# A change to a kernel

A Trainium2 kernel in raw Bass. Each change is traced through the code before it is run; then its result is given, and at the end why.

## The inputs

From the reference program:

~~~python
kernel_name = 'mk_seq_postln_d1_jaxref_r4_5f08f1'
~~~

The reference program's inputs, by name, type and shape:

~~~text
L0_attn_x: float32 [2, 2048, 256]
L0_attn_w_in: float32 [256, 1288]
L0_attn_conv_w: float32 [768, 4]
L0_attn_conv_b: float32 [768]
L0_attn_dt_bias: float32 [8]
L0_attn_a_log: float32 [8]
L0_attn_d_skip: float32 [8]
L0_attn_norm_w: float32 [512]
L0_attn_w_out: float32 [512, 256]
L0_attn_w_fc: float32 [256, 1024]
L0_attn_w_proj: float32 [1024, 256]
L0_ffn_w1_w: float32 [1024, 256]
L0_ffn_w1_s: float32 [1024]
L0_ffn_w2_w: float32 [1024, 256]
L0_ffn_w2_s: float32 [1024]
L0_ffn_h1_w: float32 [1024, 1024]
L0_ffn_h1_s: float32 [1024]
L0_ffn_h2_w: float32 [1024, 1024]
L0_ffn_h2_s: float32 [1024]
L0_ffn_w3_w: float32 [256, 1024]
L0_ffn_w3_s: float32 [256]
~~~

## The kernel

This version passes the check below. Parts that the changes do not touch are left out, as marked.

~~~python
from contextlib import ExitStack
import concourse.bass as bass
from concourse import mybir
# ... lines 4 to 9 stand in the diff
P = 128
TILE = 512
CH = TILE // P
D = 256
KD = D // P
INNER = 512
KI = INNER // P
HEADS = 8
HDIM = INNER // HEADS
# ... lines 19 to 22 left out
PROJ = 2 * INNER + 2 * P + HEADS
HID = 4 * D
KH = HID // P
EPS_OUT = 1.1920929e-07
# ... lines 27 to 32 stand in the diff
M_ACT = [f"fc{j}" for j in range(KH)]
FM_ACT = F_ACT[:7] + [n for c in range(CH) for n in (f"fc{c}", f"z{c}")] + M_ACT[CH:]
C_DVE = ["gb0"]
for _c in range(CH):
    C_DVE += [f"gb{_c + 1}"] * (_c < CH - 1) + [f"yT{_c - 1}"] * (_c > 0)
    C_DVE += [f"yoff{_c}", f"ydiag{_c}"] + [f"wo{_c - 1}"] * (_c > 0)
F_DVE = ["xnT0", "xnT1"]
TURN_XN = CH - 2
_at = C_DVE.index(f"wo{TURN_XN - 1}") + 1
CF_DVE = C_DVE[:_at] + F_DVE + C_DVE[_at:]
M_DVE = [f"yT{CH - 1}", f"wo{CH - 1}", "hT0", "hT1"]
FIRST = (F_ACT, F_DVE, F_DVE)
# ... lines 45 to 50 stand in the diff
NBA, NBD = 3 * KH, KD + KH
FFN_COLS = {"w1": (0, KD, HID), "w2": (KD * HID, KD, HID), "h1": (2 * KD * HID, KH, HID),
            "h2": ((2 * KD + KH) * HID, KH, HID), "w3": ((2 * KD + 2 * KH) * HID, KH, D)}
FFN_WORDS = (2 * KD + 2 * KH) * HID + KH * D
CHECKS = 4
class Where:
    def __init__(self, orders, i):
        self.orders = orders
        self.base = [0 if orders is FIRST else len(f) + len(o) * i for f, o in zip(FIRST, LOOP)]
        self.first = [0 if orders is FIRST else len(f) for f in FIRST]
    def act(self, name):
        return self.base[0] + self.orders[0].index(name)
    def dve(self, name):
        return self.base[1] + self.orders[1].index(name)
    def hi(self, name):
        return self.base[2] + self.orders[2].index(name)
    def act_bank(self, name):
        return (self.first[0] + self.orders[0].index(name)) % ACT_BANKS
    def dve_bank(self, name):
        return ACT_BANKS + (self.first[1] + self.orders[1].index(name)) % DVE_BANKS
def ge(eng, s, value):
    if not (isinstance(value, int) and value <= 0):
        eng.wait_ge(s, value)
def post_ln_block(nc, x, w_in, conv_w, conv_b, dt_bias, a_log, d_skip, norm_w, w_out, w_fc, w_proj,
# ... lines 75 to 82 left out
    with ctx:
        def sb(name, shape, dt=F32, into=ctx):
            return into.enter_context(nc.sbuf_tensor(name, shape, dt))
        def sem(name):
            return ctx.enter_context(nc.semaphore(name))
        class Steps:
            def __init__(self, eng, s, base):
                self.eng, self.s, self.base, self.n = eng, s, base, 0
            def mark(self, ins):
                self.n += 1
                ins.then_inc(self.s, 1)
                return self.n
            def wait(self, n):
                self.eng.wait_ge(self.s, self.base + n)
            def link(self, ins):
                self.wait(self.mark(ins))
        def layer_norm_stats(step, src, bn, mv, eps):
            for c in range(CH):
                step.mark(nc.vector.bn_stats(bn[:, c, :], src[:, c, :]))
            step.wait(step.n)
            tt, ts = nc.vector.tensor_tensor, nc.vector.tensor_scalar
            step.mark(tt(mv[:, 0, :], bn[:, :, 1], bn[:, :, 4], ALU.add))
            step.mark(tt(mv[:, 2, :], bn[:, :, 1], bn[:, :, 4], ALU.subtract))
            step.link(tt(mv[:, 1, :], bn[:, :, 2], bn[:, :, 5], ALU.add))
            step.mark(ts(mv[:, 0, :], mv[:, 0, :], 0.5, None, ALU.mult))
            step.mark(tt(mv[:, 2, :], mv[:, 2, :], mv[:, 2, :], ALU.mult))
            step.link(ts(mv[:, 1, :], mv[:, 1, :], 1.0 / D, eps, ALU.mult, ALU.add))
            return nc.vector.scalar_tensor_tensor(out=mv[:, 1, :], in0=mv[:, 2, :], scalar=0.25,
                                                  in1=mv[:, 1, :], op0=ALU.mult, op1=ALU.add)
# ... lines 112 to 114 left out
        banks = [ctx.enter_context(nc.psum_tensor(f"bank{i}", [P, 512], F32)) for i in range(8)]
        raw = nc.dram_tensor("ffn_raw", (P, FFN_WORDS), F32, kind="Internal").ap()
        x1_dram = nc.dram_tensor("x1_rows", (N, D), F32, kind="Internal").ap()
        ident, ones = sb("ident", [P, P]), sb("ones", [P, P])
# ... lines 119 to 126 left out
        s_masks = sem("masks_ready")
        s_stage = [sem(f"{n}_staged") for n in ("w_in", "w_out", "w_fc", "w_proj")]
        s_nw = sem("w_out_scaled")
        s_whi = sem("weight_hi_ready")
        s_wlo = sem("weight_lo_ready")
# ... lines 132 to 136 left out
        def load_ffn(sp, name, dst, s):
            at, k, n = FFN_COLS[name]
            sp.dma_start(dst[:].bitcast(F32), raw[:, at:at + k * n].rearrange("p (k n) -> p k n", k=k)).then_inc(s, 16)
        a_ctx = ctx.enter_context(ExitStack())
# ... lines 141 to 146 stand in the diff
        w_pj_hi, w_pj_lo = A("w_pj_hi", [P, KH, D], F32R), A("w_pj_lo", [P, KH, D], F32R)
        conv_w_sb, conv_b_sb = A("conv_w_sb", [P, MC, TAPS]), A("conv_b_sb", [P, MC])
        dt_bias_b, neg_a, dskip_b = A("dt_bias_b", [P, HEADS]), A("neg_a", [P, HEADS]), A("dskip_b", [P, HEADS])
        norm_w_sb, a_log_b = A("norm_w_sb", [P, KI]), A("a_log_b", [P, HEADS])
        x_res = A("x_res", [P, CH, D])
        junk = A("junk", [P, INNER])
        xn = A("xn", [P, CH, D])
        xnT_hi, xnT_lo = A("xnT_hi", [P, KD, TILE], F32R), A("xnT_lo", [P, KD, TILE], F32R)
        xp = A("xp", [P, MC, HALO + TILE])
# ... lines 156 to 173 stand in the diff
        MB = 3
        m_fc = A("m_fc", [P, 2, TILE])
        m_hi, m_lo = A("m_hi", [P, MB, TILE], F32R), A("m_lo", [P, MB, TILE], F32R)
        x1 = A("x1", [P, CH, D])
        chk = A("chk", [P, PIECE])
        st_bank = banks[5]
        pj_banks = banks[6:8]
        staged = [(xp[:].rearrange("p m n -> p (m n)")[:, 0:KD * PROJ], w_in_hi, w_in_lo, w_in),
# ... lines 182 to 189 left out
        s_ai = sem("act_item_ready")
        s_ad = sem("act_item_drained")
        s_di = sem("dve_item_ready")
        s_dd = sem("dve_item_drained")
        s_hi = sem("activation_hi_ready")
        s_dtl = sem("dt_log_ready")
        s_dtv = sem("dt_biased")
        s_a = sem("a_ready")
        s_cv = sem("conv_ready")
# ... lines 199 to 206 stand in the diff
        s_sup = sem("state_updated")
        s_y = sem("y_ready")
# ... lines 209 to 228 left out
        def m_split(eng, i, j):
            if j < CH:
# ... lines 231 to 237 stand in the diff
                def load_x(t, at):
                    ge(sp, s_xres, t)
                    sp.dma_start(x_in[:], rows(x, at)).then_inc(s_x, 16)
                def load_piece(i, at):
                    ge(sp, s_sum, CHECKS * i)
# ... lines 243 to 251 left out
                for (dst, hi, lo, src), s in zip(staged, s_stage):
                    sp.dma_start(dst.rearrange("p (k n) -> p k n", n=src.shape[1]),
                                 src.rearrange("(k p) n -> p k n", p=P)).then_inc(s, 16)
                    if s is s_stage[0]:
                        for dst, src in ((a_log_b, a_log.partition_broadcast(P)),
# ... lines 257 to 259 left out
                            sp.dma_start(dst[:], src).then_inc(s_params, 16)
                sp.wait_ge(s_wlo, len(staged))
# ... lines 262 to 274 left out
                for n, v in enumerate((s1, s2, sh1, sh2)):
                    sp.dma_start(scale[:, n, :], v).then_inc(s_par, 16)
                sp.wait_ge(s_raw, 16 * TILES)
                sp.wait_ge(s_ai, Where(LAST, TILES - 1).act("cums") + 1)
# ... lines 279 to 285 left out
            def _(pe):
# ... lines 287 to 293 left out
                def dve_item(w, name):
                    pe.wait_ge(s_dd, w.dve(name) + 1)
                    return banks[w.dve_bank(name)]
                def dve_drained(w, name):
                    pe.wait_ge(s_dd, w.dve(name) + 1 + DVE_BANKS)
                def turn_xn(w, t):
                    pe.wait_ge(s_xn, CH * t + CH)
                    for k in range(KD):
                        b = dve_item(w, f"xnT{k}")
                        for c in range(CH):
                            last = pe.transpose(b[:, c * P:(c + 1) * P], xn[:, c, k * P:(k + 1) * P], ident[:])
                        last.then_inc(s_di, 1)
                def xbc(w, m):
                    b = act_item(w, f"xbc{m}")
                    cols = slice(INNER + m * P, INNER + (m + 1) * P)
# ... lines 309 to 311 left out
                    last.then_inc(s_ai, 1)
                def dt_rows(w):
                    b = act_item(w, "dt")
                    dve_drained(w, "xnT1")
                    cols = slice(PROJ - HEADS, PROJ)
                    for k in range(KD):
                        last = three(b[0:HEADS, :], w_in_hi[:, k, cols], w_in_lo[:, k, cols],
                                     xnT_hi[:, k, :], xnT_lo[:, k, :], k == 0, k == KD - 1)
                    last.then_inc(s_ai, 1)
                def turn_dt(w, t):
                    pe.wait_ge(s_ad, w.act("dt") + 1 + ACT_BANKS)
                    pe.wait_ge(s_sup, CH * t + 1)
                    for c in range(CH):
                        last = pe.transpose(st_bank[:, c * P:(c + 1) * P], dtT[:, c * P:(c + 1) * P], ident[:])
                    last.then_inc(s_dtt, 1)
                def z_rows(w, c):
                    b = act_item(w, f"z{c}")
                    tok = slice(c * P, (c + 1) * P)
# ... lines 330 to 332 left out
                    last.then_inc(s_ai, 1)
                def sums_of_a(w, i):
                    b = act_item(w, "cums")
                    pe.wait_ge(s_a, i + 1)
                    for n, tri in enumerate((tri_le, tri_gt, ones)):
                        last = pe.matmul(b[:, n * CH * HEADS:(n + 1) * CH * HEADS], tri[:], a, start=True, stop=True)
                    last.then_inc(s_ai, 1)
                def pre(w, i, c):
                    tok = slice(c * P, (c + 1) * P)
                    b = act_item(w, f"xt{c}")
                    pe.wait_ge(s_xc, MC * i + MC)
                    for m in range(KI):
                        last = pe.transpose(b[:, m * P:(m + 1) * P], xc[:, m, tok], ident[:])
                    last.then_inc(s_ai, 1)
                    b = dve_item(w, f"gb{c}")
# ... lines 348 to 365 stand in the diff
                        last = pe.matmul(b[:, hs], E[:, c % 2, n, :], u[:, c % 2, hs], start=True, stop=True)
                    last.then_inc(s_di, 1)
                    pe.wait_ge(s_sup, CH * i + c + 1)
                    pe.matmul(st_bank[:], Bt[:, c % 2, :], ud[:, c % 2, :], start=True, stop=True).then_inc(s_si, 1)
                def turn_y(w, i, c):
                    b = dve_item(w, f"yT{c}")
                    pe.wait_ge(s_y, CH * i + c + 1)
                    for k in range(KI):
                        last = pe.transpose(b[:, k * P:(k + 1) * P], y[:, c % 2, k * P:(k + 1) * P], ident[:])
# ... lines 375 to 382 left out
                def turn_h(w, i):
                    for k in range(KD):
                        b = dve_item(w, f"hT{k}")
                        dve_drained(w, f"wo{CH - 1}")
                        for c in range(CH):
                            last = pe.transpose(b[:, c * P:(c + 1) * P], h[:, c, k * P:(k + 1) * P], ident[:])
                        last.then_inc(s_di, 1)
                def fc(w, i, j):
# ... lines 391 to 393 left out
                    cols = slice(j * P, (j + 1) * P)
# ... lines 395 to 397 left out
                    last.then_inc(s_ai, 1)
                def proj(w, i, j):
# ... lines 400 to 402 left out
                    for c in range(CH):
                        tok = slice(c * P, (c + 1) * P)
# ... lines 405 to 408 left out
                def iteration(w, i, more):
                    sums_of_a(w, i)
                    pre(w, i, 0)
                    for c in range(CH):
                        if c < CH - 1:
                            pre(w, i, c + 1)
# ... lines 415 to 419 left out
                        if more and c == TURN_XN:
                            turn_xn(w, i + 1)
                    if more:
# ... lines 423 to 425 left out
                    if more:
# ... lines 427 to 429 left out
                    if more:
                        xbc(w, 0)
                    if more:
                        xbc(w, 1)
                    turn_h(w, i)
                    if more:
                        xbc(w, 2)
                        xbc(w, 3)
                    for j in range(KH):
                        fc(w, i, j)
                        if j > 1:
# ... lines 441 to 446 stand in the diff
                pe.wait_ge(s_masks, MASKS)
                turn_xn(w, 0)
                pe.wait_ge(s_wlo, 1)
                dt_rows(w)
                for m in CONV_ORDER:
                    xbc(w, m)
                    if m == CONV_ORDER[0]:
# ... lines 454 to 459 stand in the diff
                iteration(Where(LAST, TILES - 1), TILES - 1, False)
            @block.scalar
            def _(act):
# ... lines 463 to 466 left out
                def item(w, name):
                    act.wait_ge(s_ai, w.act(name) + 1)
                    return banks[w.act_bank(name)]
                def hi_part(w, name, dst):
                    act.wait_ge(s_di, w.dve(name) + 1)
                    nc.scalar.activation(dst, banks[w.dve_bank(name)][:], ACT.Copy).then_inc(s_hi, 1)
# ... lines 473 to 482 left out
                def xbc(w, t, m):
                    b = item(w, f"xbc{m}")
                    if m == CONV_ORDER[0]:
                        ge(act, s_halo, t)
                    nc.scalar.activation(xp[:, m, HALO:], b[:], ACT.Copy).then_inc(s_ad, 1)
                def dt_copy(w):
                    b = item(w, "dt")
                    nc.scalar.activation(dtT[0:HEADS, :], b[0:HEADS, :], ACT.Copy).then_inc(s_ad, 1)
                def softplus(step, t):
                    act.wait_ge(s_dtv, t + 1)
                    step.link(nc.scalar.activation(ab_dt, v_dt, ACT.Abs))
                    step.link(nc.scalar.activation(e_dt, ab_dt, ACT.Exp, scale=-1.0))
                    nc.scalar.activation(ln_dt, e_dt, ACT.Ln, bias=eps[:, 2:3]).then_inc(s_dtl, 1)
                def z_silu(w, t, c):
                    b = item(w, f"z{c}")
                    if c == 0:
                        ge(act, s_y, CH * t)
# ... lines 500 to 505 left out
                def pre(w, i, c):
                    b = item(w, f"xt{c}")
                    if c >= 2:
                        act.wait_ge(s_u, 3 * (CH * i + c - 1))
                    nc.scalar.activation(xt[:, c % 2, :], b[:], ACT.Copy).then_inc(s_ad, 1)
                    for half, name in enumerate(("dlo", "dhi")):
                        b = item(w, f"{name}{c}")
                        if c >= 2:
# ... lines 514 to 519 stand in the diff
                                                   accum_out=ssy[:, c:c + 1]))
                    step.link(nc.scalar.activation(lny[:, c:c + 1], ssy[:, c:c + 1], ACT.Ln,
                                                   scale=1.0 / INNER, bias=eps[:, 1:2]))
# ... lines 523 to 525 left out
                def low_sum(i, n):
                    act.wait_ge(s_low, CHECKS * i + n + 1)
                    part = chk[:, n * LOW:(n + 1) * LOW]
                    nc.scalar.activation(part, part.bitcast(I32), ACT.Copy,
# ... lines 530 to 533 left out
                def h_rms(step, w):
                    act.wait_ge(s_dd, w.dve(f"wo{CH - 1}") + 1 + DVE_BANKS)
# ... lines 536 to 540 left out
                def fc(w, i, j):
# ... lines 542 to 551 left out
                    nc.scalar.activation(m_hi[:, j % MB, :], m, ACT.Copy).then_inc(s_mh, 1)
                def iteration(w, i, more):
# ... lines 554 to 557 left out
                    nc.scalar.activation(dec[:].rearrange("p n c -> p (n c)"), b[:, 0:3 * CH * HEADS],
                                         ACT.Exp).then_inc(s_ad, 1)
                    pre(w, i, 0)
                    for c in range(CH):
                        if c < CH - 1:
                            pre(w, i, c + 1)
# ... lines 564 to 568 left out
                        if more and c == 1:
                            x_rms(step, i + 1)
                        if more and c == TURN_XN:
                            xnT(w)
                    if more:
# ... lines 574 to 578 left out
                    if more:
# ... lines 580 to 584 left out
                    if more:
                        xbc(w, i + 1, 2)
                        xbc(w, i + 1, 3)
                    for j in range(KH):
                        fc(w, i, j)
                        if more and j < CH:
# ... lines 591 to 596 stand in the diff
                step = Steps(act, s_as, 0)
                act.preload_act_table_set(LOG_EXP)
                act.wait_ge(s_masks, MASKS)
                x_rms(step, 0)
                act.wait_ge(s_stage[0], 16)
                nc.scalar.activation(flat3(w_in_hi), staged[0][0], ACT.Copy).then_inc(s_whi, 1)
                w = Where(FIRST, 0)
                xnT(w)
                act.wait_ge(s_params, 96)
                nc.scalar.activation(neg_a[:], a_log_b[:], ACT.Exp).then_inc(s_nega, 1)
                act.wait_ge(s_wlo, 1)
                dt_copy(w)
                for j, m in enumerate(CONV_ORDER):
# ... lines 610 to 612 left out
                    if j % 2:
# ... lines 614 to 616 left out
                            act.wait_ge(s_nw, KI)
                        nc.scalar.activation(flat3(staged[n][1]), staged[n][0], ACT.Copy).then_inc(s_whi, 1)
                for c in range(CH):
# ... lines 620 to 625 stand in the diff
                    iteration(Where(LOOP, i), i, True)
                iteration(Where(LAST, TILES - 1), TILES - 1, False)
            @block.gpsimd
            def _(pool):
                pool.memset(ident[:], 0.0).then_inc(s_masks, 1)
                pool.memset(ones[:], 1.0).then_inc(s_masks, 1)
                for n, v in enumerate((EPS_OUT, EPS_GATE, 1.0, -0.5)):
                    pool.memset(eps[:, n:n + 1], v).then_inc(s_masks, 1)
                pool.memset(S[:, 0, :], 0.0).then_inc(s_masks, 1)
                pool.memset(dtT[:], 0.0).then_inc(s_masks, 1)
                pool.wait_ge(s_masks, 2)
                pool.affine_select(out=ident[:], in_=ident[:], compare_op=ALU.not_equal, fill=1.0, base=0,
                                   pattern=[[-1, P]], channel_multiplier=1).then_inc(s_masks, 1)
                pool.affine_select(out=tri_le[:], in_=ones[:], compare_op=ALU.is_ge, fill=0.0, base=0,
# ... lines 640 to 646 stand in the diff
                    pool.wait_ge(s_whi, n + 1)
# ... lines 648 to 660 stand in the diff
                                            ALU.pow).then_inc(s_rsv, 1)
                def iteration(w, i, more, first=False):
                    for c in range(CH):
                        b, o = c % 2, 1 - c % 2
                        hs = slice(c * HEADS, (c + 1) * HEADS)
# ... lines 666 to 668 left out
                        nc.gpsimd.tensor_tensor(heads(u[:, b, :]), heads(xt[:, b, :]), bc(dt[:, hs]),
                                                ALU.mult).then_inc(s_u, 1)
                        pool.wait_ge(s_u, 3 * (CH * i + c) + 1)
                        nc.gpsimd.tensor_tensor(heads(ud[:, b, :]), heads(u[:, b, :]), bc(dec[:, 1, hs]),
                                                ALU.mult).then_inc(s_u, 1)
                        if c >= 2:
                            pool.wait_ge(s_rsy, CH * i + c - 1)
                            pool.wait_ge(s_di, w.dve(f"yT{c - 2}") + 1)
                        nc.gpsimd.tensor_tensor(heads(y[:, b, :]), heads(xt[:, b, :]), bc(dskip_b[:]),
                                                ALU.mult).then_inc(s_u, 1)
# ... lines 679 to 686 stand in the diff
                        pool.wait_ge(s_mh, KH * i + j + 1)
# ... lines 688 to 701 stand in the diff
                iteration(Where(LAST, TILES - 1), TILES - 1, False)
            @block.vector
            def _(dve):
                dve.sem_inc(s_dd, DVE_BANKS)
                dve.sem_inc(s_sup, 1)
                dve.sem_inc(s_pjd, 1)
                heads = lambda ap: ap.rearrange("p (h d) -> p h d", h=HEADS)
# ... lines 709 to 715 stand in the diff
                def lo_part(w, name, hi, lo):
                    dve.wait_ge(s_hi, w.hi(name) + 1)
                    nc.vector.tensor_tensor(lo, banks[w.dve_bank(name)][:], hi.bitcast(F32),
                                            ALU.subtract).then_inc(s_dd, 1)
                def norm_x(t):
                    dve.wait_ge(s_rsx, t + 1)
                    for c in range(CH):
                        nc.vector.tensor_scalar(xn[:, c, :], x_in[:, c, :], rsx[:, c:c + 1], None,
                                                ALU.mult).then_inc(s_xn, 1)
# ... lines 725 to 727 left out
                def taps(step, w, t, ms):
                    marks = {}
                    for tap in range(TAPS):
                        for m in ms:
                            src = xp[:, m, tap:tap + TILE]
                            cw = conv_w_sb[:, m, tap:tap + 1]
                            if tap == 0:
                                dve.wait_ge(s_ad, w.act(f"xbc{m}") + 1 + ACT_BANKS)
                                marks[m] = step.mark(nc.vector.tensor_scalar(xc[:, m, :], src, cw, None, ALU.mult))
                                continue
                            step.wait(marks[m])
                            ins = nc.vector.scalar_tensor_tensor(out=xc[:, m, :], in0=src, scalar=cw,
                                                                 in1=xc[:, m, :], op0=ALU.mult, op1=ALU.add)
                            if tap == TAPS - 1:
                                ins.then_inc(s_cv, 1)
                            else:
                                marks[m] = step.mark(ins)
                def bias_dt(t):
                    dve.wait_ge(s_dtt, t + 1)
                    nc.vector.tensor_tensor(chunks(v_dt), st_bank[:].rearrange("p (c n) -> p c n", c=CH)[:, :, 0:HEADS], per_chunk(dt_bias_b[:]),
                                            ALU.add).then_inc(s_dtv, 1)
                def dt_and_a(step, t):
                    dve.wait_ge(s_dtl, t + 1)
                    step.link(nc.vector.tensor_scalar(c_dt, e_dt, 1.0, -1.0, ALU.add, ALU.add))
                    step.link(nc.vector.tensor_tensor(r_dt, e_dt, c_dt, ALU.subtract))
# ... lines 753 to 775 stand in the diff
                    dve.wait_ge(s_u, 3 * (CH * i + c) + 3)
                    nc.vector.tensor_tensor(heads(tmp[:]), heads(b[:]),
                                            dec[:, 0, hs].unsqueeze(2).broadcast_to([P, HEADS, HDIM]),
                                            ALU.mult).then_inc(s_dd, 1)
                    b = item(w, f"ydiag{c}")
                    step.link(nc.vector.tensor_tensor(yc, yc, b[:], ALU.add))
                    nc.vector.tensor_tensor(tmp[:], tmp[:], yc, ALU.add).then_inc(s_dd, 1)
# ... lines 783 to 785 left out
                    ins = nc.vector.tensor_tensor(o, o, st_bank[:], ALU.add)
                    if c < CH - 1:
                        ins.then_inc(s_sup, 1)
                    else:
                        step.link(ins)
                        nc.vector.tensor_tensor(o.bitcast(I32), o.bitcast(I32),
                                                keep[:, bass.ds(i, 1)].broadcast_to([P, INNER]),
                                                ALU.bitwise_and).then_inc(s_sup, 1)
                    dve.wait_ge(s_dd, w.dve(f"ydiag{c}") + 1 + DVE_BANKS)
                    nc.vector.tensor_tensor(yc, tmp[:], z_s[:, c, :], ALU.mult).then_inc(s_y, 1)
                def yT(w, c):
                    lo_part(w, f"yT{c}", flat3(yT_hi), flat3(yT_lo))
                def add_out(w, i, c):
# ... lines 799 to 801 left out
                    nc.vector.scalar_tensor_tensor(out=h[:, c, :], in0=b[:, 0:D], scalar=rsy[:, c:c + 1],
                                                   in1=x_res[:, c, :], op0=ALU.mult, op1=ALU.add).then_inc(s_dd, 1)
# ... lines 804 to 812 left out
                def m_lo_part(i, j):
                    dve.wait_ge(s_mh, KH * i + j + 1)
                    nc.vector.tensor_tensor(m_lo[:, j % MB, :], m_fc[:, j % 2, :], m_hi[:, j % MB, :].bitcast(F32),
                                            ALU.subtract).then_inc(s_mld, 1)
                def x_plus_h(step, w):
                    dve.wait_ge(s_dd, w.dve("hT1") + 1 + DVE_BANKS)
                    step.mark(nc.vector.tensor_tensor(x_res[:], x_res[:], h[:], ALU.add))
                    return step.n
                def sum_x1(step, i, xh):
# ... lines 822 to 824 left out
                    step.wait(xh)
                    for c in range(CH):
                        nc.vector.scalar_tensor_tensor(
                            out=x1[:, c, :], in0=pj_banks[c // 2][:, (c % 2) * D:(c % 2 + 1) * D],
                            scalar=r2h[:, c:c + 1], in1=x_res[:, c, :], op0=ALU.mult, op1=ALU.add).then_inc(s_pjd, 1)
# ... lines 830 to 833 left out
                def scale_x1(i):
                    dve.wait_ge(s_rsv, i + 1)
                    for c in range(CH):
                        nc.vector.tensor_scalar(x1[:, c, :], x1[:, c, :], mv[:, 0, c:c + 1], rsv[:, c:c + 1],
                                                ALU.subtract, ALU.mult).then_inc(s_x1, 1)
                def keep_x(t):
                    nc.vector.tensor_copy(x_res[:], x_in[:]).then_inc(s_xres, 1)
# ... lines 841 to 850 stand in the diff
                            norm_x(i + 1)
                        main(step, w, i, c)
                        if c > 0:
                            add_out(w, i, c - 1)
                        if more and c == TURN_XN:
# ... lines 856 to 862 left out
                    if more:
# ... lines 864 to 868 left out
                    if more:
                        taps(step, w, i + 1, (5,))
                        taps(step, w, i + 1, (0, 1))
                        dt_and_a(step, i + 1)
                        taps(step, w, i + 1, (2, 3))
# ... lines 874 to 879 stand in the diff
                        keep_x(i + 1)
                    else:
                        norm_x1(i)
                        scale_x1(i)
                    assert step.n == (per if more else CM_STEPS), step.n
                nc.vector.memset(keep[:], -1).then_inc(s_start, 1)
                for n, t in enumerate(range(SEQ_TILES - 1, TILES, SEQ_TILES)):
                    dve.wait_ge(s_start, n + 1)
# ... lines 888 to 893 stand in the diff
                                        ALU.subtract).then_inc(s_wlo, 1)
                xnT(w)
                dve.wait_ge(s_stage[1], 16)
                dve.wait_ge(s_params, 96)
                for k in range(KI):
                    part = staged[1][0][:, k * D:(k + 1) * D]
                    nc.vector.tensor_scalar(part, part, norm_w_sb[:, k:k + 1], None, ALU.mult).then_inc(s_nw, 1)
                dve.wait_ge(s_wlo, 1)
                nc.vector.memset(xp[:, :, 0:HALO], 0.0).then_inc(s_start, 1)
                dve.wait_ge(s_nega, 1)
                nc.vector.tensor_scalar(neg_a[:], neg_a[:], -1.0, None, ALU.mult).then_inc(s_nega, 1)
# ... lines 905 to 907 left out
                taps(step, w, 0, (0, 1))
                dve.wait_ge(s_nega, 2)
# ... lines 910 to 915 stand in the diff
                with dve.Fori(1, TILES - 1) as i:
                    iteration(Where(LOOP, i), i, True)
                iteration(Where(LAST, TILES - 1), TILES - 1, False)
# ... lines 919 to 960 left out
        with nc.Block() as block:
# ... lines 962 to 986 left out
            def _(pe):
# ... lines 988 to 993 left out
                def turn(t):
                    pe.wait_ge(s_x1i, 16 * t + 16)
                    for k in range(KD):
                        b = dve_item(t, k - KD)
                        for c in range(CH):
                            last = pe.transpose(b[:, c * P:(c + 1) * P], x1_in[:, c, k * P:(k + 1) * P], ident[:])
                        last.then_inc(s_ti, 1)
                def tile(i, exact, more, first):
                    def two(o, w, hi, lo, first, last, rows_out=False):
                        for n, v in enumerate((lo, hi)):
# ... lines 1004 to 1009 left out
                    for j in range(KH):
                        cols = slice(j * P, (j + 1) * P)
# ... lines 1012 to 1015 left out
                    def channel(layer, w, hi, lo, j):
                        b = act_item(i, layer * KH + j)
                        cols = slice(j * P, (j + 1) * P)
# ... lines 1019 to 1023 left out
                    def out_rows(j):
# ... lines 1025 to 1027 left out
                        for c in range(CH):
                            tok = slice(c * P, (c + 1) * P)
# ... lines 1030 to 1051 left out
                pe.matmul(banks[0][0:1, 0:2], low_all[:], ones[:, 0:2], start=True, stop=True).then_inc(s_flagp, 1)
# ... lines 1053 to 1064 left out
            def _(act):
                act.sem_inc(s_gd, B_ACT_BANKS)
                act.wait_ge(s_par, 64)
                def turned(t):
                    for k in range(KD):
                        act.wait_ge(s_ti, NBD * t + k + 1)
                        nc.scalar.activation(x1T_hi[:, k, :], t_bank(k)[:], ACT.Copy).then_inc(s_thi, 1)
                def tile(i, more):
# ... lines 1073 to 1075 left out
                    def gate_hi(j):
                        act.wait_ge(s_td, NBD * i + KD + j + 1 + B_DVE_BANKS)
                        nc.scalar.activation(hA_hi[:, j, :], full[:, j % FULL, :], ACT.Copy).then_inc(s_ghi, 1)
# ... lines 1079 to 1102 left out
            def _(dve):
                dve.sem_inc(s_td, B_DVE_BANKS)
                dve.sem_inc(s_accd, 1)
                nc.vector.reduce_sum(low_all[:], lowsum[:], AX.X).then_inc(s_all, 1)
# ... lines 1107 to 1110 left out
                def turned(t):
                    for k in range(KD):
                        dve.wait_ge(s_thi, KD * t + k + 1)
                        nc.vector.tensor_tensor(x1T_lo[:, k, :], t_bank(k)[:], x1T_hi[:, k, :].bitcast(F32),
                                                ALU.subtract).then_inc(s_td, 1)
                def keep_rows(t):
                    nc.vector.tensor_copy(x1_res[:], x1_in[:]).then_inc(s_kept, 1)
                def tile(i, more, first):
                    def lo(n, hi, lo):
                        nc.vector.tensor_tensor(lo, full[:, n % FULL, :], hi.bitcast(F32), ALU.subtract).then_inc(s_split, 1)
                    def gated(j):
# ... lines 1122 to 1125 left out
                        nc.vector.scalar_tensor_tensor(out=full[:, j % FULL, :], in0=t_bank(KD + j)[:],
                                                       scalar=scale[:, 1, j:j + 1], in1=gate[:, j % 2, :],
                                                       op0=ALU.mult, op1=ALU.mult).then_inc(s_td, 1)
# ... lines 1129 to 1148 left out
                def finish(i, more):
# ... lines 1150 to 1152 left out
                    for n in range(2):
                        nc.vector.tensor_tensor(o_sb[:, 2 * n:2 * n + 2, :], acc[n][:].rearrange("p (c n) -> p c n", c=2),
                                                s3_b[:].unsqueeze(1).broadcast_to([P, 2, D]), ALU.mult).then_inc(s_accd, 1)
# ... lines 1156 to 1159 left out
                    step.wait(step.n)
# ... lines 1161 to 1165 left out
                    for c in range(CH):
                        nc.vector.tensor_scalar(o_sb[:, c, :], o_sb[:, c, :], mv_b[:, 0, c:c + 1], rsv_b[:, c:c + 1],
                                                ALU.subtract, ALU.mult).then_inc(s_o, 1)
# ... lines 1169 to 1213 left out
~~~

## The check

Each version is built for the chip and then run in the instruction-level simulator with its race detector on. The run must end, and the outputs must be finite and agree with the reference within bounds. A version can fail by a data race, a semaphore race, a deadlock, NaN or inf, wrong values, a read of memory that it has not written, or a refusal by the build. The simulator fills memory that was never written with NaN and refuses most reads of bytes that still belong to an earlier tile.

## Change 1, to the kernel above

~~~diff
--- before.py
+++ after.py
@@ -4,6 +4,7 @@
 F32 = mybir.dt.float32
 F32R = mybir.dt.float32r
 I32 = mybir.dt.int32
+BF16 = mybir.dt.bfloat16
 ALU = mybir.AluOpType
 ACT = mybir.ActivationFunctionType
 AX = mybir.AxisListType
@@ -27,6 +28,7 @@
 EPS_GATE = 1e-05
 EPS_LN = 1e-05
 LOW_BITS = 0xFFF
+FAR = 1e30
 CONV_ORDER = (4, 5, 0, 1, 2, 3)
 F_ACT = ["dt"] + [f"xbc{m}" for m in CONV_ORDER] + [f"z{c}" for c in range(CH)]
 C_ACT = ["cums"] + [f"{n}{c}" for c in range(CH) for n in ("xt", "dlo", "dhi")]
@@ -45,6 +47,7 @@
 HI = lambda order: [n for n in order if "T" in n]
 LOOP = (C_ACT + FM_ACT, CF_DVE + M_DVE, HI(CF_DVE + M_DVE))
 LAST = (C_ACT + M_ACT, C_DVE + M_DVE, HI(C_DVE + M_DVE))
+CUM_AT = CH + 1
 ACT_BANKS, DVE_BANKS = 2, 3
 assert len(LOOP[0]) % ACT_BANKS == 0 and len(LOOP[1]) % DVE_BANKS == 0
 B_ACT_BANKS, B_DVE_BANKS = 4, 2
@@ -141,6 +144,9 @@
         A = lambda name, shape, dt=F32: sb(name, shape, dt, a_ctx)
         tri_le = A("tri_le", [P, P])
         tri_gt = A("tri_gt", [P, P])
+        tri_mid = A("tri_mid", [P, P])
+        ident_b, never = A("ident_b", [P, P], BF16), A("never", [P, P], BF16)
+        own_head, own_chunk = A("own_head", [P, HEADS]), A("own_chunk", [P, CH])
         keep = A("keep", [P, TILES], I32)
         w_out_hi, w_out_lo = A("w_out_hi", [P, KI, D], F32R), A("w_out_lo", [P, KI, D], F32R)
         w_fc_hi, w_fc_lo = A("w_fc_hi", [P, KD, HID], F32R), A("w_fc_lo", [P, KD, HID], F32R)
@@ -156,18 +162,22 @@
         xc = A("xc", [P, MC, TILE])
         z_s = A("z_s", [P, CH, INNER])
         dtT = A("dtT", [P, TILE])
-        sm = A("sm", [P, 9, CH * HEADS])
-        v_dt, ab_dt, e_dt, ln_dt, c_dt, r_dt, l_dt, dt, a = (sm[:, i, :] for i in range(9))
+        sm = A("sm", [P, 8, CH * HEADS])
+        v_dt, ab_dt, e_dt, ln_dt, c_dt, r_dt, l_dt, dt = (sm[:, i, :] for i in range(8))
+        a4 = A("a4", [P, 4, CH * HEADS])
+        a = a4[:, 0, :]
         dec = A("dec", [P, 3, CH * HEADS])
         stat = A("stat", [P, 9, CH])
         ssx, lnx, rsx, ssy, lny, rsy, ssh, lnh, r2h = (stat[:, i, :] for i in range(9))
         bn, mv, rsv = A("bn", [P, CH, 6]), A("mv", [P, 3, CH]), A("rsv", [P, CH])
-        RA = A("RA", [P, 2, HEADS, P])
+        cum_l, cum_s = A("cum_l", [P, P], F32R), A("cum_s", [P, P], F32R)
+        to_l, from_s = A("to_l", [P, HEADS, P], F32R), A("from_s", [P, CH, P], F32R)
         E = A("E", [P, 2, HEADS, P])
-        Gm, Bt = A("Gm", [P, 2, P]), A("Bt", [P, 2, P])
+        Bt = A("Bt", [P, 2, P])
         xt, u, ud, y = (A(n, [P, 2, INNER]) for n in ("xt", "u", "ud", "y"))
         S = A("S", [P, 2, INNER])
         tmp = A("tmp", [P, INNER])
+        half = tmp[:, 0:P]
         yT_hi, yT_lo = A("yT_hi", [P, KI, P], F32R), A("yT_lo", [P, KI, P], F32R)
         h = A("h", [P, CH, D])
         hT_hi, hT_lo = A("hT_hi", [P, KD, TILE], F32R), A("hT_lo", [P, KD, TILE], F32R)
@@ -199,8 +209,11 @@
         s_xc = sem("xc_ready")
         s_halo = sem("halo_kept")
         s_start = sem("halo_and_state_cleared")
-        s_ra = sem("masked_a_ready")
-        s_M = sem("decayed_scores_ready")
+        s_own = sem("own_masks_ready")
+        s_cum = sem("sums_to_chunk_middle_ready")
+        s_chi = sem("sum_hi_ready")
+        s_clo = sem("sum_lo_ready")
+        s_dop = sem("decay_operands_ready")
         s_u = sem("u_ready")
         s_sdec = sem("state_decayed")
         s_si = sem("state_item_ready")
@@ -231,7 +244,7 @@
                 eng.wait_ge(s_ml, CH * i + j + 1)
             else:
                 eng.wait_ge(s_mld, (KH - CH) * i + j - CH + 1)
-        MASKS = 12
+        MASKS = 16
         with nc.Block() as block:
             @block.sync
             def _(sp):
@@ -348,18 +361,26 @@
                     pe.transpose(b[:, P:2 * P], xc[:, KI, tok], ident[:])
                     pe.matmul(b[:, 0:P], xc[:, KI, tok], xc[:, KI + 1, tok], start=True, stop=True,
                               skip_group_check=True).then_inc(s_di, 1)
-                    for half, name in enumerate(("dlo", "dhi")):
+                    for n, name in enumerate(("dlo", "dhi")):
                         b = act_item(w, f"{name}{c}")
-                        pe.wait_ge(s_ra, CH * i + c + 1)
-                        src = RA[:, c % 2, half * 4:half * 4 + 4, :].rearrange("p h l -> p (h l)")
-                        pe.matmul(b[:], tri_gt[:], src, start=True, stop=True).then_inc(s_ai, 1)
+                        if c == 0 and n == 0:
+                            pe.wait_ge(s_dop, 2 * i + 2)
+                        src = to_l[:, n * 4:n * 4 + 4, :].rearrange("p h l -> p (h l)")
+                        pe.matmul(b[:], from_s[:, c, :], src, start=True, stop=False)
+                        pe.matmul(b[:].rearrange("p (h l) -> p h l", l=P), ident_b[:],
+                                  never[:].unsqueeze(1).broadcast_to([P, 4, P]), start=False,
+                                  stop=True).then_inc(s_ai, 1)
+                def sums_to_middle(t):
+                    pe.wait_ge(s_a, t + 1)
+                    pe.matmul(st_bank[:, 0:P], a4[:].rearrange("p r n -> p (r n)"), tri_mid[:], start=True,
+                              stop=True).then_inc(s_cum, 1)
                 def main(w, i, c):
                     tok = slice(c * P, (c + 1) * P)
                     b = dve_item(w, f"yoff{c}")
                     pe.wait_ge(s_sdec, CH * i + c + 1)
                     pe.matmul(b[:], xc[:, KI + 1, tok], S[:, c % 2, :], start=True, stop=True).then_inc(s_di, 1)
                     b = dve_item(w, f"ydiag{c}")
-                    pe.wait_ge(s_M, CH * i + c + 1)
+                    pe.wait_ge(s_dd, w.dve(f"gb{c}") + 1 + DVE_BANKS)
                     pe.wait_ge(s_u, 3 * (CH * i + c) + 2)
                     for n in range(HEADS):
                         hs = slice(n * HDIM, (n + 1) * HDIM)
@@ -441,6 +462,8 @@
                             proj(w, i, j - 2)
                         if more and j < CH:
                             z_rows(w, j)
+                        if more and j == CUM_AT:
+                            sums_to_middle(i + 1)
                     proj(w, i, KH - 2)
                     proj(w, i, KH - 1)
                 w = Where(FIRST, 0)
@@ -454,6 +477,7 @@
                         turn_dt(w, 0)
                 for c in range(CH):
                     z_rows(w, c)
+                sums_to_middle(0)
                 pe.wait_ge(s_wlo, len(staged))
                 with pe.Fori(0, TILES - 1) as i:
                     iteration(Where(LOOP, i), i, True)
@@ -514,6 +538,11 @@
                             act.wait_ge(s_di, w.dve(f"ydiag{c - 2}") + 1)
                         dst = E[:, c % 2, half * 4:half * 4 + 4, :].rearrange("p h l -> p (h l)")
                         nc.scalar.activation(dst, b[:], ACT.Exp).then_inc(s_ad, 1)
+                def sums_hi(t):
+                    act.wait_ge(s_cum, t + 1)
+                    ge(act, s_dop, 2 * t)
+                    for dst, r in ((cum_l, slice(0, P // 2)), (cum_s, slice(P // 2, P))):
+                        nc.scalar.activation(dst[r, :], st_bank[r, 0:P], ACT.Copy).then_inc(s_chi, 1)
                 def gate_rms(step, w, i, c):
                     act.wait_ge(s_y, CH * i + c + 1)
                     step.link(nc.scalar.activation(junk[:], y[:, c % 2, :], ACT.Square,
@@ -591,6 +620,8 @@
                             z_silu(w, i + 1, j)
                         if more and j < MC:
                             conv_silu(i + 1, j)
+                        if more and j == CUM_AT:
+                            sums_hi(i + 1)
                     act.preload_act_table_set(LOG_EXP)
                     h_rms(step, w)
                     assert step.n == (per if more else C_STEPS), step.n
@@ -620,6 +651,7 @@
                     z_silu(w, 0, c)
                 for n in range(MC):
                     conv_silu(0, n)
+                sums_hi(0)
                 act.wait_ge(s_wlo, len(staged))
                 assert step.n == X_STEPS + DT_STEPS
                 with act.Fori(0, TILES - 1) as i:
@@ -640,7 +672,13 @@
                                    pattern=[[1, P]], channel_multiplier=-1).then_inc(s_masks, 1)
                 pool.affine_select(out=tri_gt[:], in_=ones[:], compare_op=ALU.is_gt, fill=0.0, base=0,
                                    pattern=[[-1, P]], channel_multiplier=1).then_inc(s_masks, 1)
+                pool.affine_select(out=half, in_=ones[:], compare_op=ALU.is_ge, fill=0.0, base=P // 2 - 1,
+                                   pattern=[[0, P]], channel_multiplier=-1).then_inc(s_masks, 1)
                 pool.memset(rsv[:], 0.0).then_inc(s_masks, 1)
+                pool.wait_ge(s_masks, MASKS - 3)
+                nc.gpsimd.tensor_copy(ident_b[:], ident[:]).then_inc(s_masks, 1)
+                nc.gpsimd.tensor_scalar(never[:], tri_le[:], -1.0, FAR, ALU.add, ALU.mult).then_inc(s_masks, 1)
+                nc.gpsimd.tensor_tensor(tri_mid[:], tri_le[:], half, ALU.subtract).then_inc(s_masks, 1)
                 for n in range(1, len(staged)):
                     st, hi, lo, _ = staged[n]
                     pool.wait_ge(s_wlo, n)
@@ -648,13 +686,19 @@
                     nc.gpsimd.tensor_tensor(flat3(lo), st, flat3(hi).bitcast(F32), ALU.subtract).then_inc(s_wlo, 1)
                 bc = lambda ap: ap.unsqueeze(2).broadcast_to([P, HEADS, HDIM])
                 heads = lambda ap: ap.rearrange("p (h d) -> p h d", h=HEADS)
-                def masked_a(w, i, c):
-                    if c >= 2:
-                        pool.wait_ge(s_ai, w.act(f"dhi{c - 2}") + 1)
+                def decay_operands(w, t):
+                    pool.wait_ge(s_clo, 2 * t + 2)
+                    if w is None:
+                        pool.wait_ge(s_own, 4)
+                        pool.wait_ge(s_wlo, len(staged))
+                    else:
+                        pool.wait_ge(s_ai, w.act(f"dhi{CH - 1}") + 1)
                     nc.gpsimd.tensor_tensor(
-                        RA[:, c % 2, :, :],
-                        a[:, c * HEADS:(c + 1) * HEADS].unsqueeze(2).broadcast_to([P, HEADS, P]),
-                        tri_le[:].unsqueeze(1).broadcast_to([P, HEADS, P]), ALU.mult).then_inc(s_ra, 1)
+                        to_l[:], cum_l[:].bitcast(F32).unsqueeze(1).broadcast_to([P, HEADS, P]),
+                        own_head[:].unsqueeze(2).broadcast_to([P, HEADS, P]), ALU.mult).then_inc(s_dop, 1)
+                    nc.gpsimd.tensor_tensor(
+                        from_s[:], cum_s[:].bitcast(F32).unsqueeze(1).broadcast_to([P, CH, P]),
+                        own_chunk[:].unsqueeze(2).broadcast_to([P, CH, P]), ALU.mult).then_inc(s_dop, 1)
                 def x1_rstd(i):
                     pool.wait_ge(s_mv, i + 1)
                     nc.gpsimd.tensor_tensor(rsv[:], mv[:, 1, :], eps[:, 3:4].broadcast_to([P, CH]),
@@ -679,8 +723,6 @@
                         pool.wait_ge(s_sup, CH * i + c + 1)
                         nc.gpsimd.tensor_tensor(heads(S[:, o, :]), heads(S[:, b, :]), bc(dec[:, 2, hs]),
                                                 ALU.mult).then_inc(s_sdec, 1)
-                        if c < CH - 2:
-                            masked_a(w, i, c + 2)
                         if c == 1 and not first:
                             x1_rstd(i - 1)
                     for j in range(CH):
@@ -688,14 +730,10 @@
                         nc.gpsimd.tensor_tensor(m_lo[:, j % MB, :], m_fc[:, j % 2, :], m_hi[:, j % MB, :].bitcast(F32),
                                                 ALU.subtract).then_inc(s_ml, 1)
                     if more:
-                        pool.wait_ge(s_a, i + 2)
-                        masked_a(w, i + 1, 0)
-                        masked_a(w, i + 1, 1)
+                        decay_operands(w, i + 1)
                     else:
                         x1_rstd(i)
-                pool.wait_ge(s_a, 1)
-                for c in range(2):
-                    masked_a(Where(FIRST, 0), 0, c)
+                decay_operands(None, 0)
                 iteration(Where(LOOP, 0), 0, True, first=True)
                 with pool.Fori(1, TILES - 1) as i:
                     iteration(Where(LOOP, i), i, True)
@@ -709,7 +747,7 @@
                 per_chunk = lambda ap: ap.unsqueeze(1).broadcast_to([P, CH, HEADS])
                 chunks = lambda ap: ap.rearrange("p (c h) -> p c h", c=CH)
                 F_STEPS = MC * (TAPS - 1) + 4
-                CM_STEPS = 2 * CH + 2
+                CM_STEPS = CH + 2
                 def item(w, name):
                     dve.wait_ge(s_di, w.dve(name) + 1)
                     return banks[w.dve_bank(name)]
@@ -753,23 +791,30 @@
                     step.link(nc.vector.tensor_tensor(l_dt, ln_dt, r_dt, ALU.add))
                     step.link(nc.vector.scalar_tensor_tensor(out=dt, in0=v_dt, scalar=0.0, in1=l_dt,
                                                              op0=ALU.max, op1=ALU.add))
-                    nc.vector.tensor_tensor(chunks(a), chunks(dt), per_chunk(neg_a[:]), ALU.mult).then_inc(s_a, 1)
+                    nc.vector.tensor_tensor(a4[:].rearrange("p r (c h) -> p r c h", c=CH),
+                                            chunks(dt).unsqueeze(1).broadcast_to([P, 4, CH, HEADS]),
+                                            neg_a[:].unsqueeze(1).unsqueeze(1).broadcast_to([P, 4, CH, HEADS]),
+                                            ALU.mult).then_inc(s_a, 1)
+                def sums_lo(t):
+                    dve.wait_ge(s_chi, 2 * t + 2)
+                    for dst, n in ((cum_l, 1), (cum_s, 3)):
+                        r = slice(n * 32, n * 32 + 32)
+                        nc.vector.tensor_tensor(dst[r, :], st_bank[r, 0:P], dst[r, :].bitcast(F32),
+                                                ALU.subtract).then_inc(s_clo, 1)
                 def halo(t):
                     dve.wait_ge(s_cv, MC * t + MC)
                     k = keep[:, bass.ds(t, 1)].unsqueeze(2).broadcast_to([P, MC, HALO])
                     nc.vector.tensor_tensor(xp[:, :, 0:HALO].bitcast(I32), xp[:, :, TILE:].bitcast(I32), k,
                                             ALU.bitwise_and).then_inc(s_halo, 1)
-                def pre(step, w, i, c):
+                def pre(w, i, c):
                     b = item(w, f"gb{c}")
                     if c >= 2:
                         dve.wait_ge(s_si, CH * i + c - 1)
-                    g = step.mark(nc.vector.tensor_tensor(Gm[:, c % 2, :], b[:, 0:P], tri_le[:], ALU.mult))
-                    nc.vector.tensor_copy(Bt[:, c % 2, :], b[:, P:2 * P]).then_inc(s_dd, 1)
+                    nc.vector.tensor_copy(Bt[:, c % 2, :], b[:, P:2 * P])
                     dve.wait_ge(s_ad, w.act(f"dhi{c}") + 1 + ACT_BANKS)
-                    step.wait(g)
                     e = E[:, c % 2, :, :]
-                    nc.vector.tensor_tensor(e, e, Gm[:, c % 2, :].unsqueeze(1).broadcast_to([P, HEADS, P]),
-                                            ALU.mult).then_inc(s_M, 1)
+                    nc.vector.tensor_tensor(e, e, b[:, 0:P].unsqueeze(1).broadcast_to([P, HEADS, P]),
+                                            ALU.mult).then_inc(s_dd, 1)
                 def main(step, w, i, c):
                     yc, hs = y[:, c % 2, :], slice(c * HEADS, (c + 1) * HEADS)
                     b = item(w, f"yoff{c}")
@@ -841,10 +886,10 @@
                 def iteration(w, i, more, first=False):
                     per = F_STEPS + CM_STEPS
                     step = Steps(dve, s_ds, F_STEPS + per * i)
-                    pre(step, w, i, 0)
+                    pre(w, i, 0)
                     for c in range(CH):
                         if c < CH - 1:
-                            pre(step, w, i, c + 1)
+                            pre(w, i, c + 1)
                         if c > 0:
                             yT(w, c - 1)
                         if more and c == TURN_XN:
@@ -874,6 +919,8 @@
                         halo(i + 1)
                     for j in range(CH, KH):
                         m_lo_part(i, j)
+                        if more and j == CH:
+                            sums_lo(i + 1)
                     sum_x1(step, i, xh)
                     dve.wait_ge(s_pjd, CH * i + CH + 1)
                     if more:
@@ -888,6 +935,13 @@
                     nc.vector.memset(keep[:, t:t + 1], 0).then_inc(s_start, 1)
                 step = Steps(dve, s_ds, 0)
                 norm_x(0)
+                dve.wait_ge(s_masks, MASKS)
+                nc.vector.reduce_sum(own_head[:], ident[:].rearrange("p (j h) -> p h j", h=HEADS),
+                                     AX.X).then_inc(s_own, 1)
+                nc.vector.tensor_reduce(own_chunk[:], ident[:].rearrange("p (r c h) -> p c r h", c=CH, h=HEADS),
+                                        AX.XY, ALU.add).then_inc(s_own, 1)
+                nc.vector.memset(cum_l[P // 2:P, :].bitcast(F32), -1.0).then_inc(s_own, 1)
+                nc.vector.memset(cum_s[0:P // 2, :].bitcast(F32), 1.0).then_inc(s_own, 1)
                 w = Where(FIRST, 0)
                 dve.wait_ge(s_whi, 1)
                 nc.vector.tensor_tensor(flat3(w_in_lo), staged[0][0], flat3(w_in_hi).bitcast(F32),
@@ -910,6 +964,7 @@
                 dt_and_a(step, 0)
                 taps(step, w, 0, (2, 3))
                 halo(0)
+                sums_lo(0)
                 keep_x(0)
                 assert step.n == F_STEPS
                 iteration(Where(LOOP, 0), 0, True, first=True)
~~~

### Trace

1. The hunks in order.
 - Constants: BF16, FAR = 1e30, CUM_AT = CH+1 = 5.
 - SBUF: adds tri_mid, ident_b, never, own_head, own_chunk, a4, cum_l, cum_s, to_l and from_s; `half` is a view of tmp. RA, Gm and one row of sm go.
 - Semaphores: s_ra and s_M become s_own, s_cum, s_chi, s_clo and s_dop. MASKS goes from 12 to 16.
 - PE: dlo/dhi become an F32R matmul plus a bf16 matmul in one group. sums_to_middle writes st_bank (bank 5). ydiag waits on s_dd instead of s_M.
 - ACT: sums_hi reads bank 5 and writes cum_l and cum_s.
 - Pool: four new mask operations; decay_operands replaces masked_a.
 - DVE: a4 is written four times wide; sums_lo is added; pre loses Gm, the Bt copy loses its increment, and the E product increments s_dd; startup builds own_head, own_chunk and two memsets. CM_STEPS becomes CH+2.

2. Space per partition. Removed: RA 8192, Gm 1024, sm 128, in all 9344 bytes. Added: 512+256+256+32+16+512+1024+4096+2048 = 8752. The total shrinks.

3. Do the masks count to 16? Memsets of ident, ones, four of eps, S and dtT give 8. Four affine_selects give 12, rsv 13, three more operations 16. `pool.wait_ge(s_masks, MASKS - 3)` needs 13, exactly all earlier ones, so ident, tri_le and half are complete. half is in tmp, which DVE first writes in main, after `dve.wait_ge(s_masks, MASKS)`. The count agrees.

4. Is the algebra right? a4 flattened puts row p = 32r+8c+h. tri_mid is 1[k<=l] - 1[k<=63], so bank row p holds cum(l) - cum(63) for (c,h). cum_l: rows 0-31 hi, rows 32-63 lo, rows 64-127 -1. cum_s: rows 0-63 +1, rows 64-95 hi, rows 96-127 lo. own_head selects p%8 == h; own_chunk, by "(r c h)", selects (p//8)%4 == c. The product gives for [s,(h l)]: hi_l+lo_l-hi_s-lo_s, the sum of a over s+1..l. The earlier matmul with tri_gt gave the same for s<=l.

5. Does the mask replace `tri_le` in Gm? ident_b.T @ never is 0 for s<=l and about -1e30 above that. 1e30 fits bf16, and ident times a finite value makes no NaN. Exp of it is 0, so E times raw G is zero where it must be. Every pair is finite before Exp, and positive differences sit only under the mask. `start=False` adds to the same 512 columns that the first matmul wrote.

6. Operand legality. a4's product has three free dims on each operand, some of step 0. Reduction XY keeps c. ACT copies partitions 0-63 and 64-127; DVE takes 32-63 and 96-127, with matching starts for input and output. The E product has one PSUM input, `b[:, 0:P]`, so the limit of one tensor input from PSUM holds. GpSimd touches only SBUF. to_l and from_s are written as F32R, so the matmul reads rounded data.

7. Bank 5 sharing. turn_dt(t) writes it; bias_dt reads it and increments s_dtv. That feeds softplus, s_dtl, dt_and_a, s_a. `pe.wait_ge(s_a, t + 1)` therefore orders sums_to_middle behind the read. ACT reads after s_cum, DVE after `s_chi, 2 * t + 2`, so the two engines do not share the bank at once. The next writer is the state matmul of chunk 0. Its s_sup wait is already met for i=0 (1 >= 1); does anything hold it? PE first passes `pe.wait_ge(s_dop, 2 * i + 2)`, and Pool raised that after `s_clo, 2 * t + 2`. That protects the bank for every i. The next turn_dt waits s_sup >= CH*t+1.

8. Reuse of cum and to_l. For t=1, sums_hi waits s_dop >= 2, so Pool's reads for t=0 are complete. decay_operands(w, 1) waits s_clo >= 4 and s_ai past dhi3 of iteration 0, PE's last read of to_l and from_s. First use: `s_own, 4` covers the memsets and selectors. In LAST, `more` is false for sums_to_middle, sums_hi, sums_lo and decay_operands, so none of their counts is left waiting.

9. Deadlock around j = 5. PE: fc(5), proj(3), sums_to_middle. ACT: fc(5), conv_silu(5), sums_hi. DVE: taps, dt_and_a, halo, m_lo_part(4), sums_lo, m_lo_part(5). proj(3) needs Pool's m_lo for j=3, and Pool runs decay_operands only after j=0..3. DVE has passed dt_and_a before m_lo_part(4). ACT's fc(7) needs m_fc slot 1 from m_lo_part(5), after sums_lo, whose source sums_hi stands before fc(6). There is no cycle in the printed order. At startup PE's sums_to_middle(0) follows z_rows, ACT's sums_hi(0) follows conv_silu, and DVE's sums_lo(0) follows halo(0); Pool waits behind them. Lines of fc and proj left out are not guessed at.

10. Item counts on s_dd. pre(c) now increments once, on the E product, where formerly the Bt copy did; order in C_DVE is unchanged. PE's ydiag wait is idx(gb c)+1+3, with 3 set by `dve.sem_inc(s_dd, DVE_BANKS)`. The bank is held longer, until dhi c is drained, but PE issues dhi c directly after gb c and before the next claim on that bank (gb1 to gb2, gb0 to ydiag0). The step counter loses exactly CH marks, matching CM_STEPS = CH + 2.

11. Is Bt published? `nc.vector.tensor_copy(Bt[:, c % 2, :], b[:, P:2 * P])` carries no increment. The following E product increments s_dd, and PE waits for that before ydiag and then the state matmul. The Trainium skill's VectorE page says the next operation does not start until the pipe empties, yet warns that this gap is no visibility fence for a same-engine read directly after the write. Here the reader is PE, after a complete 1024-element DVE operation with its own semaphore; the PSUM page calls the VectorE queue strict FIFO. The product does not read Bt, so the same-engine hazard does not arise. A checker that demands an increment on each producer would object; otherwise the wait orders it.

12. Waits lost with masked_a. Pool's `s_a, i + 2` also ordered its reads of dt. s_clo follows s_a through PE, ACT and DVE, so dt remains ordered. The dhi{c-2} guard protected RA only, which is gone.

13. Weighing: no printed line yields wrong arithmetic, an unclosed reuse or a cycle. The riskiest access is PE's read of Bt, closed by `pe.wait_ge(s_dd, w.dve(f"gb{c}") + 1 + DVE_BANKS)`; next is bank 5, closed by the s_dop wait. The expectation is that the version passes.

Verdict before the run: it passes the check (chance of passing: 77 in 100).

### Result

The version passed the check. It also gave the right result on a Trainium2 chip.

## Why change 1 passed

A near version failed with a data race:

~~~text
RaceCondition: Serialization hazard (Pool instruction with Q7 core 4 reading SBUF partitions 64-79 then Pool instruction with Q7 core 0 reading SBUF partitions 64-79): the earlier instruction is Pool instruction #22 and engine Pool is only synchronized with Pool instructions through #21 when the current instruction issues; two Q7 cores both reading, or both writing, the same 16 SBUF partitions at the same time can corrupt data and hang the Pool engine (seen on trn2 hardware). Make the Pool engine wait for the earlier instruction's completion before it issues the current one.
Earlier instruction:
[cut]
~~~

From that version to this one (the hunks that bear on the fault; 13 others are left out):

~~~diff
--- before.py
+++ after.py
@@ -168,11 +171,12 @@
         ssx, lnx, rsx, ssy, lny, rsy, ssh, lnh, r2h = (stat[:, i, :] for i in range(9))
         bn, mv, rsv = A("bn", [P, CH, 6]), A("mv", [P, 3, CH]), A("rsv", [P, CH])
-        cum = A("cum", [P, P], F32R)
+        cum_l, cum_s = A("cum_l", [P, P], F32R), A("cum_s", [P, P], F32R)
         to_l, from_s = A("to_l", [P, HEADS, P], F32R), A("from_s", [P, CH, P], F32R)
         E = A("E", [P, 2, HEADS, P])
-        Gm, Bt = A("Gm", [P, 2, P]), A("Bt", [P, 2, P])
+        Bt = A("Bt", [P, 2, P])
         xt, u, ud, y = (A(n, [P, 2, INNER]) for n in ("xt", "u", "ud", "y"))
         S = A("S", [P, 2, INNER])
         tmp = A("tmp", [P, INNER])
+        half = tmp[:, 0:P]
         yT_hi, yT_lo = A("yT_hi", [P, KI, P], F32R), A("yT_lo", [P, KI, P], F32R)
         h = A("h", [P, CH, D])
@@ -684,13 +689,15 @@
                 def decay_operands(w, t):
                     pool.wait_ge(s_clo, 2 * t + 2)
-                    if w is not None:
+                    if w is None:
+                        pool.wait_ge(s_own, 4)
+                        pool.wait_ge(s_wlo, len(staged))
+                    else:
                         pool.wait_ge(s_ai, w.act(f"dhi{CH - 1}") + 1)
-                    top, low = slice(0, P // 2), slice(P // 2, P)
                     nc.gpsimd.tensor_tensor(
-                        to_l[top, :, :], cum[top, :].bitcast(F32).unsqueeze(1).broadcast_to([P // 2, HEADS, P]),
-                        own_head[top, :].unsqueeze(2).broadcast_to([P // 2, HEADS, P]), ALU.mult).then_inc(s_dop, 1)
+                        to_l[:], cum_l[:].bitcast(F32).unsqueeze(1).broadcast_to([P, HEADS, P]),
+                        own_head[:].unsqueeze(2).broadcast_to([P, HEADS, P]), ALU.mult).then_inc(s_dop, 1)
                     nc.gpsimd.tensor_tensor(
-                        from_s[low, :, :], cum[low, :].bitcast(F32).unsqueeze(1).broadcast_to([P // 2, CH, P]),
-                        own_chunk[low, :].unsqueeze(2).broadcast_to([P // 2, CH, P]), ALU.mult).then_inc(s_dop, 1)
+                        from_s[:], cum_s[:].bitcast(F32).unsqueeze(1).broadcast_to([P, CH, P]),
+                        own_chunk[:].unsqueeze(2).broadcast_to([P, CH, P]), ALU.mult).then_inc(s_dop, 1)
                 def x1_rstd(i):
                     pool.wait_ge(s_mv, i + 1)
@@ -937,11 +941,6 @@
                 nc.vector.tensor_reduce(own_chunk[:], ident[:].rearrange("p (r c h) -> p c r h", c=CH, h=HEADS),
                                         AX.XY, ALU.add).then_inc(s_own, 1)
-                dve.wait_ge(s_own, 2)
-                low, top = slice(P // 2, P), slice(0, P // 2)
-                nc.vector.tensor_scalar(to_l[low, :, :],
-                                        own_head[low, :].unsqueeze(2).broadcast_to([P // 2, HEADS, P]), -1.0, None,
-                                        ALU.mult).then_inc(s_fix, 1)
-                nc.vector.tensor_copy(from_s[top, :, :],
-                                      own_chunk[top, :].unsqueeze(2).broadcast_to([P // 2, CH, P])).then_inc(s_fix, 1)
+                nc.vector.memset(cum_l[P // 2:P, :].bitcast(F32), -1.0).then_inc(s_own, 1)
+                nc.vector.memset(cum_s[0:P // 2, :].bitcast(F32), 1.0).then_inc(s_own, 1)
                 w = Where(FIRST, 0)
                 dve.wait_ge(s_whi, 1)
~~~

The near version gave Pool operands that start in the middle of the partitions. Its second decay product read `cum[low, :]` and `own_chunk[low, :]`, with `low = slice(P // 2, P)`. Pool cores are counted from an operand's start partition, so core 0 served partitions 64-79 there. In an operand that starts at partition 0, core 4 serves them. The message reports exactly that pair: core 4 reading 64-79 in instruction #22, then core 0 reading them with Pool synchronized only through #21. The message does not name the instructions; likely #22 is the last weight split and the current one the `from_s` product. `s_clo` is raised by DVE and does not order Pool's own earlier instruction.

This version puts the constants into `cum_l` and `cum_s` by DVE memsets, and both products cover `to_l[:]` and `from_s[:]`. Every Pool operand printed here starts at partition 0, so core k keeps the same 16 partitions. `pool.wait_ge(s_wlo, len(staged))` also holds the first products until the splits are complete. The deciding rule, on two reads by different cores, comes from the message; the Trainium skill's GPSIMD page supports the lack of a barrier between cores, with stale reads as its case.

The trace in hindsight. The deciding arguments were steps 7, 8 and 11: bank 5 reuse closed by the `s_dop` wait, reuse of `to_l` closed by `s_ai`, and `Bt` published by the product behind it. The result agrees with all three, and the unmarked `Bt` copy drew no complaint. The recounts hold: 9344 bytes removed, 8752 added, 16 masks, CH marks fewer. The trace missed the near version's risk: step 6 says "GpSimd touches only SBUF" and never looks at the start partitions of Pool operands against the neighbouring Pool instruction. In step 9 the claim that ACT's fc(7) needs `m_lo_part(5)` rests on left-out lines.

To carry over. When a change adds Pool instructions on a slice of the partitions, compare each operand's start partition with those of the preceding Pool instructions; where a different core gets the same 16 partitions, even for reading only, Pool must wait for the earlier one's completion or the operands must share a start.
